# A change to a kernel

A Trainium2 kernel in raw Bass. Each change is traced through the code before it is run; then its result is given, and at the end why.

## The inputs

From the reference program:

~~~python
kernel_name = 'mk_prb_d1_jaxref_r8_e9d5bd'
_drawn_inputs = setup_inputs
def setup_inputs(seed: int=0):
    np.random.seed(seed)
    _w = jnp.asarray
    def _L0_attn_setup():
        import jax, jax.numpy as jnp
        import numpy as np
        EMB, KDIM, B, S = (128, 64, 8, 256)
        key = jax.random.key(seed)
        kx, kq, kk, kv1, kv2 = jax.random.split(key, 5)
        def xavier(k, shape):
            fan_in, fan_out = shape
            lim = (6.0 / (fan_in + fan_out)) ** 0.5
            return jax.random.uniform(k, shape, jnp.float32, -lim, lim)
        return {'x': jax.random.normal(kx, (B, S, EMB), jnp.float32), 'w_q': xavier(kq, (EMB, KDIM)), 'w_k': xavier(kk, (EMB, KDIM)), 'w_v1': xavier(kv1, (EMB, KDIM)), 'w_v2': xavier(kv2, (KDIM, EMB))}
    _L0_attn_in = _L0_attn_setup()
    def _L0_ffn_setup():
        import jax, jax.numpy as jnp
        import numpy as np
        E = 16
        H = 128
        F = 256
        TOP_K = 1
        B, S = (2, 128)
        key = jax.random.key(seed)
        ks = jax.random.split(key, 7)
        s = 0.02
        return {'hidden_states': jax.random.normal(ks[0], (B, S, H), jnp.float32), 'w_router': jax.random.normal(ks[1], (E, H), jnp.float32) * s, 'gate_up_proj': jax.random.normal(ks[2], (E, H, 2 * F), jnp.float32) * s, 'down_proj': jax.random.normal(ks[3], (E, F, H), jnp.float32) * s, 'w_gate': jax.random.normal(ks[4], (F, H), jnp.float32) * s, 'w_up': jax.random.normal(ks[5], (F, H), jnp.float32) * s, 'w_down': jax.random.normal(ks[6], (H, F), jnp.float32) * s}
    _L0_ffn_in = _L0_ffn_setup()
    _d = {'L0_attn_x': _L0_attn_in['x'], 'L0_attn_w_q': _L0_attn_in['w_q'], 'L0_attn_w_k': _L0_attn_in['w_k'], 'L0_attn_w_v1': _L0_attn_in['w_v1'], 'L0_attn_w_v2': _L0_attn_in['w_v2'], 'L0_ffn_w_router': _L0_ffn_in['w_router'], 'L0_ffn_gate_up_proj': _L0_ffn_in['gate_up_proj'], 'L0_ffn_down_proj': _L0_ffn_in['down_proj'], 'L0_ffn_w_gate': _L0_ffn_in['w_gate'], 'L0_ffn_w_up': _L0_ffn_in['w_up'], 'L0_ffn_w_down': _L0_ffn_in['w_down']}
    _x0 = _d['L0_attn_x']
    _d['L0_attn_x'] = jax.random.normal(jax.random.fold_in(jax.random.key(seed), 1), (4, 1024, 128), dtype=_x0.dtype)
    del _x0
    return _d
def setup_inputs(seed=0):
    import zlib
    import numpy as np
    out = dict(_drawn_inputs(seed))
    spreads = {}
    factors = {'L0_ffn_w_router': 8.0,
     'L0_ffn_gate_up_proj': 8.0,
     'L0_ffn_down_proj': 8.0,
     'L0_ffn_w_gate': 6.961,
     'L0_ffn_w_up': 6.905,
     'L0_ffn_w_down': 6.879}
    for name, (base, spread) in spreads.items():
        noise = np.random.default_rng([zlib.crc32(name.encode()), seed]).standard_normal(out[name].shape)
        drawn = base * np.exp(spread * noise) if base else spread * noise
        out[name] = jnp.asarray(drawn.astype(out[name].dtype))
    for name, factor in factors.items():
        out[name] = (out[name] * factor).astype(out[name].dtype)
    return out
~~~

## The kernel

This version passes the check below. Parts that the changes do not touch are left out, as marked.

~~~python
from contextlib import ExitStack
import numpy as np
import concourse.bass as bass
import concourse.mybir as mybir
from concourse.alu_op_type import AluOpType as ALU
ACT = mybir.ActivationFunctionType
AX = mybir.AxisListType
F32 = mybir.dt.float32
F32R = mybir.dt.float32r
BF16 = mybir.dt.bfloat16
I32 = mybir.dt.int32
U32 = mybir.dt.uint32
U16 = mybir.dt.uint16
P = 128
GT = 4
GC = GT * P
EPS = 1e-5
MASKED = -3.0e38
NO_TOKEN = 1 << 20
def build(nc, x, w_small, w_gate_up, w_down, scratch, y_rows, out):
    B, S, EMB = x.shape
    NT = B * S // P
    NG = NT // GT
    BT = S // P
    BG = BT // GT
    NE, FE = w_down.shape[1], w_down.shape[2]
    KD = 64
    FC = FE // P
    NS = scratch.shape[0] // P
    NP = NS // 2
    ID, SCORE, ROW = P, P + 1, P + 2
    VR = KD + NE
    EB = NE // B
# ... lines 34 to 40 left out
    WS = DOWN0 + FC * P
    assert w_small.shape[1] == WS
    STEPS = GT + 2 * GT
    with ExitStack() as ctx:
        top = [(nc.sbuf_base + 31) // 32 * 32]
        def size(shape, dt):
            n = 2 if dt in (BF16, U16) else 4
            for d in shape[1:]:
                n *= d
            return (n + 31) // 32 * 32
        def sb(name, shape, dt=F32):
            t = nc.alloc_sbuf_tensor_at(name, shape, dt, offset=top[0])
            top[0] += size(shape, dt)
            return t
        def overlay(start, parts):
            got = []
            for name, shape, dt in parts:
                got.append(nc.alloc_sbuf_tensor_at(name, shape, dt, offset=start))
                start += size(shape, dt)
            return got, start
# ... lines 61 to 63 left out
        rows = sb("rows", [P, NT, ROW])
        rows_end = top[0]
        qk_all = sb("qk_all", [P, NT * P])
        vr_all = sb("vr_all", [P, NT, VR])
        weh = sb("weh", [P, NE, 2 * FE], F32R)
        we_raw = nc.alloc_sbuf_tensor_at("we_raw", [P, NE, 2 * FE], F32, offset=top[0])
        wel = sb("wel", [P, NE, 2 * FE], F32R)
        wed = sb("wed", [P, NE, FE])
        identf = sb("identf", [P, P])
        wv2 = sb("wv2", [P, P])
        identb = sb("identb", [P, P], BF16)
        causal = sb("causal", [P, P], BF16)
        before = sb("before", [P, P], BF16)
# ... lines 77 to 86 left out
        total, diff, sq, m2, both, var = [sb(f"ln{i}", [P, BT]) for i in range(6)]
# ... lines 88 to 106 left out
        att_start = top[0]
# ... lines 108 to 118 left out
        hot_size = 2 * size([P, BT, NE], F32) + size([P, BT], F32)
        hot_eq, hot_sel, hot_first = a[2 * XB + 2 * FC:]
        c, c_end = overlay(att_start, [(f"prob{i}", [P, (i + 1) * P], F32) for i in PROB_ORDER]
                           + [(f"pt{n}", [P, GC], F32) for n in range(PTS)]
                           + [(f"mixed{g}", [P, GC], F32) for g in range(BG)])
        prob, pt, mixed = [c[PROB_ORDER.index(i)] for i in range(BT)], c[BT:BT + PTS], c[BT + PTS:]
        (rt_over,), b_end = overlay(c_end, [("rt_over", [1, NS, NE], F32)])
        d, d_end = overlay(rows_start, [(f"xeh{q}", [P, 2, P], F32R) for q in range(2)]
                           + [(f"xel{q}", [P, 2, P], F32R) for q in range(2)]
                           + [(f"esg{q}", [P, 2, FE], F32) for q in range(2)]
                           + [(f"eh{q}", [P, 2, FE], F32) for q in range(2)]
                           + [(f"eht{q}", [P, 2, FC, P], F32) for q in range(2)])
        xeh, xel, esg, eh, eht = [d[2 * n:2 * n + 2] for n in range(5)]
# ... lines 132 to 134 left out
        assert max(a_end, b_end, y_end, last_end) <= nc.sbuf_usable_end, (a_end, b_end, y_end, nc.sbuf_usable_end)
        def psum(name, cols):
            return ctx.enter_context(nc.psum_tensor(name, [P, cols], F32))
        big = [psum(f"big{n}", 2 * GC) for n in range(2)]
        mid = [psum(f"mid{n}", GC) for n in range(2)]
        acc = [psum(f"acc{n}", GC) for n in range(2)]
        right = big[1][:, GC:2 * GC]
        def sem(name, n=None):
            if n is None:
                return ctx.enter_context(nc.semaphore(name))
            return [ctx.enter_context(nc.semaphore(f"{name}{i}")) for i in range(n)]
        x_group_loaded = sem("x_group_loaded", 2)
        x_loaded, we_loaded, wed_loaded = sem("x_loaded", B), sem("we_loaded", B), sem("wed_loaded")
        ws_loaded = sem("ws_loaded")
        blanked, scratch_blank = sem("blanked"), sem("scratch_blank")
        const_made, const_step = sem("const_made"), sem("const_step")
        ws_split, ws_hi = sem("ws_split"), sem("ws_hi")
        wv2_loaded = sem("wv2_loaded")
        mixed_kept, mixed_out = sem("mixed_kept", 2), sem("mixed_out", 2)
        last_kept, last_out, left_done = sem("last_kept"), sem("last_out"), sem("left_done")
        ln_step, var_ready, rstd_ready = sem("ln_step"), sem("var_ready"), sem("rstd_ready")
        xn_ready, xt_done = sem("xn_ready", 2), sem("xt_done", 2)
        xt_kept = sem("xt_kept", 2)
        xth_ready, xtl_ready = sem("xth_ready", 2), sem("xtl_ready", 2)
        vr_done, vr_kept = sem("vr_done", 2), sem("vr_kept", 2)
        qk_done, qk_kept = sem("qk_done", 2), sem("qk_kept", 2)
# ... lines 161 to 172 left out
        pt_done, pt_ready, pv_done = sem("pt_done"), sem("pt_ready"), sem("pv_done")
        rden_ready, att_added, out_written = sem("rden_ready"), sem("att_added", 2), sem("out_written")
# ... lines 175 to 180 left out
        y_back, y_summed, last_summed = sem("y_back", 2 * B), sem("y_summed"), sem("last_summed")
# ... lines 182 to 187 left out
        def score_block(i):
            at = (i % 2) * GC if i < GT else 0
            return big[i // 2 if i < GT else i % 2], at
        def weighed(b, g, r):
            if b == B - 1 and g == 1:
                return acc[1][:, 0:P] if r == GT - 1 else big[r // 2][:, r % 2 * GC:r % 2 * GC + P]
            return acc[g][:, r * P:(r + 1) * P]
        def xt_bank(g):
            return g if g < 2 else 0 if g == 2 else 1
        def flat(ap):
            return ap.rearrange("p a b -> p (a b)")
        def spread(ap, n):
            return ap[:, :, None].to_broadcast([ap.shape[0], ap.shape[1], n])
        def repeat(ap, n):
            return ap[:, None, :].to_broadcast([ap.shape[0], n, ap.shape[1]])
        def live(p):
            return 0 <= p < NP
        SENT = [sum(used_tiles for used_tiles in ([2] * (NP - 1) + [1])[r::NY]) for r in range(NY)]
        def rows_at(p):
            return big[0] if isinstance(p, int) and p == 0 else mid[0]
        def used(p):
            return 1 if isinstance(p, int) and p == NP - 1 else 2
        @block.sync
        def _(sp):
            def load_x(b):
                sp.dma_start(res[:, b * BT:(b + 1) * BT, :], x_tiles[:, b * BT:(b + 1) * BT, :]
                             ).then_inc(x_loaded[b], 16)
            def load_x_group(u):
                t = slice(u * GT, (u + 1) * GT)
                sp.dma_start(res[:, t, :], x_tiles[:, t, :]).then_inc(x_group_loaded[u], 16)
# ... lines 218 to 220 left out
            def load_weights(b):
                e = slice(b * EB, (b + 1) * EB)
                sp.dma_start(we_raw[:, e, :], w_gate_up[:, e, :]).then_inc(we_loaded[b], 16)
# ... lines 224 to 232 left out
            def load_raw(b):
                col = b * S
                for half in range(2):
                    at_half = slice(half * KD, (half + 1) * KD)
                    sp.dma_start(q_raw[at_half, :], qk_all[0:KD, bass.ds(col, S)]).then_inc(raw_ready, 16)
                    sp.dma_start(k_raw[b % 2][at_half, :], qk_all[KD:P, bass.ds(col, S)]
                                 ).then_inc(raw_ready, 16)
            def store(t):
                sp.dma_start(out_tiles[:, bass.ds(t, GT), :], res[:, bass.ds(t, GT), :]).then_inc(out_written, 16)
# ... lines 242 to 256 left out
            def load_rows(first_slot, q):
                sp.dma_start(xe[q][:, :, :],
                             scratch[bass.ds(first_slot, 2 * P), :].rearrange("(v p) r -> p v r", p=P)
                             ).then_inc(xe_loaded[q], 16)
            def load_info(n):
                first = n * INFO * P
                sp.dma_start(slot_info[:, n * INFO:(n + 1) * INFO, :],
                             scratch[first:first + INFO * P, ID:ROW].rearrange("(t p) r -> p t r", p=P)
                             ).then_inc(info_loaded[n], 16)
# ... lines 266 to 284 left out
            sp.wait_ge(ey_done, NP)
            for g in READ_ORDER:
                t = slice(g * GT, (g + 1) * GT)
                sp.dma_start(expert_out[:, t, :], y_groups[g]).then_inc(y_back[g], 16)
            for g in range(ON_POOL):
                sp.wait_ge(y_summed, g + 1)
                store(g * GT)
            for g in DVE_ORDER[BG:]:
                sp.wait_ge(last_summed, DVE_ORDER.index(g) + 1)
                store(g * GT)
            sp.wait_ge(att_added[0], FIRST + B)
            store((B - 1) * BT)
            for t0, t1 in LAST_STORES:
                sp.wait_ge(last_added, t1)
                t = slice(NT - GT + t0, NT - GT + t1)
                sp.dma_start(out_tiles[:, t, :], res[:, t, :]).then_inc(out_written, 16)
            sp.wait_ge(out_written, 16 * (B * BG - 1 + len(LAST_STORES)))
            sp.wait_ge(scratch_blank, 16)
        @block.gpsimd
        def _(pool):
# ... lines 305 to 311 left out
            def rsqrt(b, u):
                half = slice(u * GT, (u + 1) * GT)
                t = slice(b % 2 * BT + u * GT, b % 2 * BT + (u + 1) * GT)
                pool.wait_ge(var_ready, b + 2 if b else u + 1)
                pool.tensor_tensor(rstd[:, t], var[:, half], minus_half[:, half], ALU.pow).then_inc(rstd_ready, 1)
            pool.memset(identb[:, :], 0.0).then_inc(const_step, 1)
            pool.memset(causal[:, :], 0.0).then_inc(const_step, 1)
# ... lines 319 to 348 left out
            def weights_lo(t):
                pool.wait_ge(weh_ready, ((t + 1) * LOW_PIECE - 1) // (2 * FE) + 1)
                cols = slice(t * LOW_PIECE, (t + 1) * LOW_PIECE)
                experts = slice(ON_DVE, NE)
                pool.tensor_tensor(flat(wel[:, experts, :])[:, cols], flat(we_raw[:, experts, :])[:, cols],
                                   flat(weh[:, experts, :])[:, cols].bitcast(F32), ALU.subtract
                                   ).then_inc(wel_ready, 1)
# ... lines 356 to 372 left out
            for t in range(NT):
# ... lines 374 to 377 left out
                weights_lo(t)
            def last_keys_hi(first, stop):
                pool.tensor_copy(k_hi[:, first:stop], k_raw[0][:, first:stop]).then_inc(k_hi_pieces, 1)
            def last_keys_lo(first, stop, n):
                pool.wait_ge(k_hi_pieces, n)
                last = pool.tensor_tensor(k_lo[:, first:stop], k_raw[0][:, first:stop],
                                          k_hi[:, first:stop].bitcast(F32), ALU.subtract)
                if first < S // 2 <= stop or stop == S:
                    last.then_inc(k_lo_ready, 1)
            def k_column(n):
                return K_FIRST + n * K_PIECE
# ... lines 389 to 392 left out
            for p in range(NP):
# ... lines 394 to 396 left out
                for t in range(2 * p, 2 * p + used(p)):
                    pool.indirect_dma_start(y_rows, bass.IndirectOffsetOnAxis(ap=slot_info[:, t, 0:1].bitcast(U32), axis=0),
                                            y[p % NY][:, t % 2, :], None, bounds_check=NT * P - 1,
                                            oob_is_err=False).then_inc(y_sent[p % NY], 16)
                    if k_column(t) < S:
                        last_keys_hi(k_column(t), k_column(t + 1))
                    if t and k_column(t - 1) < S:
                        last_keys_lo(k_column(t - 1), k_column(t), t + 1)
            for g in range(ON_POOL):
                t = slice(g * GT, (g + 1) * GT)
                pool.wait_ge(att_added[g % BG], FIRST + g // BG + 1)
                pool.wait_ge(y_back[g], 16)
                pool.tensor_tensor(flat(res[:, t, :]), flat(res[:, t, :]), flat(expert_out[:, t, :]), ALU.add
                                   ).then_inc(y_summed, 1)
        @block.vector
        def _(dve):
            mean_e, m2_e, mean_o, m2_o = (stats[:, :, i] for i in (1, 2, 4, 5))
            def ln_tiles(b, u):
                if u is None:
                    return slice(0, BT), b * (BT + 6) + 6
                return slice(u * GT, (u + 1) * GT), u * (GT + 6)
            def statistics(b, tiles):
                if not (isinstance(b, int) and b == 0):
                    dve.wait_ge(rstd_ready, 2 * b)
                for t in tiles:
                    dve.bn_stats(stats[:, t, :], flat(res[:, bass.ds(b * BT + t, 1), :])
                                 ).then_inc(ln_step, 1)
            def statistics_2(b, u=None):
                t, n0 = ln_tiles(b, u)
                dve.wait_ge(ln_step, n0 + (BT if u is None else GT))
                dve.tensor_tensor(total[:, t], mean_e[:, t], mean_o[:, t], ALU.add).then_inc(ln_step, 1)
                dve.tensor_tensor(diff[:, t], mean_e[:, t], mean_o[:, t], ALU.subtract).then_inc(ln_step, 1)
                dve.tensor_tensor(m2[:, t], m2_e[:, t], m2_o[:, t], ALU.add).then_inc(ln_step, 1)
            def statistics_3(b, u=None):
                t, n0 = ln_tiles(b, u)
                dve.wait_ge(ln_step, n0 + (BT if u is None else GT) + 3)
                if u is None:
                    for n in range(2):
# ... lines 435 to 438 left out
            def statistics_4(b, u=None):
                t, n0 = ln_tiles(b, u)
                dve.wait_ge(ln_step, n0 + (BT if u is None else GT) + 5)
                dve.scalar_tensor_tensor(out=both[:, t], in0=sq[:, t], scalar=P / 4, in1=m2[:, t], op0=ALU.mult,
                                         op1=ALU.add).then_inc(ln_step, 1)
            def statistics_5(b, u=None):
                t, n0 = ln_tiles(b, u)
                dve.wait_ge(ln_step, n0 + (BT if u is None else GT) + 6)
                dve.tensor_scalar(var[:, t], both[:, t], 1.0 / P, EPS, ALU.mult, ALU.add).then_inc(var_ready, 1)
# ... lines 448 to 456 left out
            def xt_lo(g):
                b, u = g // 2, g % 2
                dve.wait_ge(xth_ready[u], b + 1)
                dve.tensor_tensor(xtl[g % XB][:, :], qk_all[:, g * GC:(g + 1) * GC], xth[g % XB][:, :].bitcast(F32), ALU.subtract
                                  ).then_inc(xtl_ready[u], 1)
            def hidden(g, c):
                dve.wait_ge(sg_ready[c], g + 1)
                if g < NG - 1:
                    dve.wait_ge(ffn_done, FIRST + g)
                dve.tensor_tensor((h if g < NG - 1 else h_last)[c][:, :], sg[c][:, :], big[c][:, GC:2 * GC], ALU.mult).then_inc(h_ready[c], 1)
            def add_shared(g):
                b, u = g // 2, g % 2
                dve.wait_ge(ffn_done, FIRST + g + 1)
                r = flat(res[:, bass.ds(g * GT, GT), :])
                dve.tensor_tensor(r, acc[u][:, :], r, ALU.add).then_inc(shared_added[u], 1)
            def top_logit(g):
                b, u = g // 2, g % 2
                dve.wait_ge(vr_kept[u], FIRST + b + 1)
                dve.tensor_reduce(highest[:, bass.ds(g * GT, GT)], vr_all[:, bass.ds(g * GT, GT), KD:VR], AX.X,
                                  ALU.max).then_inc(top_ready, 1)
            def to_score():
                dve.wait_ge(tanh_ready, 1)
                dve.tensor_scalar(rows[:, :, SCORE], score[:, :], 0.5, 0.5, ALU.mult, ALU.add).then_inc(score_ready, 1)
# ... lines 480 to 496 left out
            def group_statistics(u):
                dve.wait_ge(x_group_loaded[u], 16)
                statistics(0, range(u * GT, (u + 1) * GT))
                for part in (statistics_2, statistics_3, statistics_4, statistics_5):
                    part(0, u)
            def batch_statistics(b):
                dve.wait_ge(x_loaded[b], 16)
                statistics(b, range(BT))
                for part in (statistics_2, statistics_3, statistics_4, statistics_5):
                    part(b)
# ... lines 507 to 547 left out
            def weights_lo(e):
                dve.wait_ge(weh_ready, NE - ON_DVE + e + 1)
                dve.tensor_tensor(flat(wel[:, e:e + 1, :]), flat(we_raw[:, e:e + 1, :]),
                                  flat(weh[:, e:e + 1, :]).bitcast(F32), ALU.subtract).then_inc(wel_ready, 1)
            def split_q_lo(b, half):
                cols = slice(half * S // 2, (half + 1) * S // 2)
                dve.wait_ge(q_hi_ready, 2 * b + half + 1)
                dve.scalar_tensor_tensor(out=q_hl[KD:P, cols], in0=q_raw[KD:P, cols], scalar=float(KD) ** -0.5,
                                         in1=q_hl[KD:P, cols].bitcast(F32), op0=ALU.mult, op1=ALU.subtract
                                         ).then_inc(q_lo_ready, 1)
            def split_k_hi(b, half):
                cols = slice(half * S // 2, (half + 1) * S // 2)
                dve.wait_ge(raw_ready, 64 * b + 64)
                dve.wait_ge(s_done, FIRST + b * BT)
                dve.tensor_copy(k_hi[:, cols], k_raw[b % 2][:, cols]).then_inc(k_hi_ready, 1)
            def split_k_lo(b, half):
                cols = slice(half * S // 2, (half + 1) * S // 2)
                dve.wait_ge(k_hi_ready, 2 * (b if b < B - 2 else b - 1) + half + 1)
                dve.tensor_tensor(k_lo[:, cols], k_raw[b % 2][:, cols], k_hi[:, cols].bitcast(F32), ALU.subtract
                                  ).then_inc(k_lo_ready, 1)
            def split_k(b, half):
                split_k_hi(b, half)
                split_k_lo(b, half)
            def sum_tiles(part):
                dve.wait_ge(onehot_ready, B)
                e = slice(part * NE // 2, (part + 1) * NE // 2)
                dve.tensor_tensor_scan(flat(upto_tile[:, e, :]), flat(same_expert[:, e, :]), flat(onehot[:, e, :]),
                                       0.0, ALU.mult, ALU.add).then_inc(tiles_summed, 1)
# ... lines 576 to 586 left out
            def place_tokens():
                dve.wait_ge(ranked, 1)
                dve.tensor_reduce(rt_slots[:, :], mid[0][:, :].rearrange("p (e t) -> p t e", t=NT), AX.X,
                                  ALU.max).then_inc(ranks_used, 1)
                dve.wait_ge(ranks_used, 1)
                dve.tensor_scalar(slot[:, :], rt_slots[:, :], -CHOSEN, None, ALU.add).then_inc(slots_ready, 1)
# ... lines 593 to 642 left out
            weights_lo(2)
            def row_max(b, *tiles):
                for i in tiles:
                    highest_score(b, i)
            def highest_score(b, i):
                dve.wait_ge(s_done, FIRST + b * BT + i + 1)
                buf, at = score_block(i)
                dve.tensor_reduce(negmax[:, i:i + 1], buf[:, at:at + (i + 1) * P], AX.X, ALU.max,
                                  negate=True).then_inc(max_ready, 1)
            def sums(b):
                dve.wait_ge(exp_done, FIRST + b * BT + BT)
                for g in range(BG):
                    dve.wait_ge(att_added[g], FIRST + b)
                dve.reciprocal(rden[:, :], den[:, :]).then_inc(rden_ready, 1)
            def add_returned(g):
                tiles = slice(g * GT, (g + 1) * GT)
                if g < BG * (B - 1):
                    dve.wait_ge(att_added[g % BG], FIRST + g // BG + 1)
                dve.wait_ge(y_back[g], 16)
                dve.tensor_tensor(flat(res[:, tiles, :]), flat(res[:, tiles, :]), flat(expert_out[:, tiles, :]),
                                  ALU.add).then_inc(last_summed, 1)
            def keep_mixed(b, g):
                dve.wait_ge(pv_done, FIRST + b * STEPS + (STEPS if g else GT))
                dve.tensor_copy(mixed[g][:, :], acc[g][:, :]).then_inc(mixed_kept[g], 1)
            def add_attention(b, g):
                if b == B - 1:
                    dve.wait_ge(last_summed, DVE_ORDER.index(b * BG + g) + 1)
                dve.wait_ge(rden_ready, FIRST + b + 1)
                dve.wait_ge(mixed_out[g], b + 1)
                for t in range(GT):
                    r = flat(res[:, b * BT + g * GT + t:b * BT + g * GT + t + 1, :])
                    last = dve.scalar_tensor_tensor(
                        out=r, in0=weighed(b, g, t), scalar=rden[:, g * GT + t:g * GT + t + 1],
                        in1=r, op0=ALU.mult, op1=ALU.add)
                last.then_inc(att_added[g], 1)
            def add_last(t):
                if t == 0:
                    dve.wait_ge(last_summed, DVE_ORDER.index(B * BG - 1) + 1)
                    dve.wait_ge(rden_ready, FIRST + B)
                dve.wait_ge(last_out, t + 1)
                r = flat(res[:, NT - GT + t:NT - GT + t + 1, :])
                dve.scalar_tensor_tensor(out=r, in0=weighed(B - 1, 1, t), scalar=rden[:, GT + t:GT + t + 1],
                                         in1=r, op0=ALU.mult, op1=ALU.add).then_inc(last_added, 1)
            def rows_lo(p, q):
                dve.wait_ge(xeh_ready, p + 1)
                n = used(p)
                dve.tensor_tensor(flat(xel[q][:, 0:n, :]), rows_at(p)[:, 0:n * P],
                                  flat(xeh[q][:, 0:n, :]).bitcast(F32), ALU.subtract).then_inc(xel_ready, 1)
            hidden(NG - 1, 0)
            weights_lo(3)
# ... lines 693 to 726 left out
            def keep_hidden(p, q):
                dve.wait_ge(eht_done, p + 1)
                dve.wait_ge(ey_done, max(p - 1, 0))
                n = used(p)
                dve.tensor_copy(eht[q][:, 0:n, :, :].rearrange("p v c t -> p (v c t)"),
                                mid[1][:, 0:n * FC * P]).then_inc(eht_ready, 1)
# ... lines 733 to 769 left out
            split_k_hi(3, 1)
            row_max(3, 0)
            split_k_lo(3, 1)
            sums(2)
            row_max(3, 1, 2)
            split_q_lo(3, 1)
            row_max(3, 3, 4, 5)
            add_attention(2, 0)
            row_max(3, 6, 7)
            keep_mixed(2, 1)
            add_returned(DVE_ORDER[0])
            add_attention(2, 1)
            add_returned(DVE_ORDER[1])
            sums(3)
            add_returned(DVE_ORDER[2])
            add_returned(DVE_ORDER[3])
            add_attention(3, 0)
            add_last(0)
            add_last(1)
            add_last(2)
            add_last(3)
        @block.scalar
        def _(act):
            def keep_xt(g):
                b, u = g // 2, g % 2
                act.wait_ge(xt_done[u], FIRST + b + 1)
                act.copy(qk_all[:, g * GC:(g + 1) * GC], acc[xt_bank(g)][:, :]).then_inc(xt_kept[u], 1)
            def xt_hi(g):
                b, u = g // 2, g % 2
                act.wait_ge(xt_kept[u], b + 1)
                if g >= XB:
                    act.wait_ge(gu_done[1], g - XB + 1)
                act.copy(xth[g % XB][:, :], qk_all[:, g * GC:(g + 1) * GC]).then_inc(xth_ready[u], 1)
            def keep_logits(g):
                b, u = g // 2, g % 2
                act.wait_ge(vr_done[u], b + 1)
                act.copy(flat(vr_all[:, g * GT:(g + 1) * GT, :]), mid[0][:, 0:GT * VR]).then_inc(vr_kept[u], 1)
            def keep_qk(g):
                b, u = g // 2, g % 2
                act.wait_ge(qk_done[u], b + 1)
                act.copy(qk_all[:, g * GC:(g + 1) * GC], mid[1][:, :]).then_inc(qk_kept[u], 1)
            def gate(g, c):
                act.wait_ge(gu_done[c], g + 1)
                act.wait_ge(h_ready[c], FIRST + g)
                act.activation(sg[c][:, :], big[c][:, 0:GC], ACT.Silu).then_inc(sg_ready[c], 1)
            def score_tanh():
                act.wait_ge(top_ready, NG)
                act.activation(score[:, :], highest[:, :], ACT.Tanh, scale=0.5).then_inc(tanh_ready, 1)
            def weights_hi(e):
                act.wait_ge(we_loaded[e // EB], 16)
                act.copy(flat(weh[:, e:e + 1, :]), flat(we_raw[:, e:e + 1, :])).then_inc(weh_ready, 1)
            def split_q_hi(b, half):
                cols = slice(half * S // 2, (half + 1) * S // 2)
                act.wait_ge(raw_ready, 64 * b + 64)
                act.wait_ge(s_done, FIRST + b * BT)
                act.mul(q_hl[:, cols], q_raw[:, cols], float(KD) ** -0.5).then_inc(q_hi_ready, 1)
            def load_table(function):
                act.activation(table_use[:, :], minus_half[:, 0:1], function)
# ... lines 828 to 899 left out
            def exp(b, *tiles):
                for i in tiles:
                    exponential(b, i)
            def exponential(b, i):
                act.wait_ge(max_ready, b * BT + i + 1)
                if not (isinstance(b, int) and b == 0):
                    act.wait_ge(pt_done, FIRST + (b - 1) * STEPS + (i if i < GT else GT + i) + 1)
                act.wait_ge(rden_ready, FIRST + b)
                buf, at = score_block(i)
                act.activation(prob[i][:, 0:(i + 1) * P], buf[:, at:at + (i + 1) * P], ACT.Exp,
                               bias=negmax[:, i:i + 1], accum_out=den[:, i:i + 1]).then_inc(exp_done, 1)
            def rows_hi(p, q):
                act.wait_ge(xet_done, p + 1)
                n = used(p)
                act.copy(flat(xeh[q][:, 0:n, :]), rows_at(p)[:, 0:n * P]).then_inc(xeh_ready, 1)
            def keep_pt(b, *steps):
                for n in steps:
                    _, c0 = block_of(n)
                    act.wait_ge(pt_done, FIRST + b * STEPS + n + 1)
                    if b or n >= PTS:
                        act.wait_ge(pv_done, FIRST + b * STEPS + n + 1 - PTS)
                    act.copy(pt[n % PTS][:, c0:GC], mid[n % 2][:, c0:GC]).then_inc(pt_ready, 1)
            def keep_mixed(b, g):
                act.wait_ge(pv_done, FIRST + b * STEPS + (STEPS if g else GT))
                act.copy(mixed[g][:, :], acc[g][:, :]).then_inc(mixed_kept[g], 1)
            def keep_last(part):
                if part == 0:
                    act.wait_ge(left_done, 1)
                else:
                    act.wait_ge(pv_done, FIRST + B * STEPS)
                cols = slice(part * GC // 2, (part + 1) * GC // 2)
                act.copy(mixed[1][:, cols], (right if part else acc[1])[:, cols]).then_inc(last_kept, 1)
            exp(0, 0, 1, 2, 3, 4)
            keep_pt(0, 0)
            exp(0, 5)
            keep_pt(0, 1)
            exp(0, 6)
            keep_pt(0, 2)
# ... lines 938 to 969 left out
            def keep_rows(p):
                act.wait_ge(ey_done, p + 1)
                r, sent = p % NY, p // NY
                if sent:
                    act.wait_ge(y_sent[r], 32 * sent)
                n = used(p)
                act.copy(flat(y[r][:, 0:n, :]), acc[0][:, 0:n * P]).then_inc(y_ready, 1)
            def step(p, q):
                if live(p - 2):
                    keep_rows(p - 2)
                expert_gate(p, q)
                rows_hi(p + 2, q)
                if p == 3:
                    split_q_hi(B - 2, 0)
                if p == 5:
                    split_q_hi(B - 2, 1)
# ... lines 986 to 1016 left out
            exp(3, 6)
            keep_pt(3, 0, 1)
            exp(3, 7)
            keep_pt(3, 2, 3)
            keep_mixed(3, 0)
            keep_pt(3, 4, 5, 6, 7, 8, 9, 10, 11)
            keep_last(0)
            keep_last(1)
        @block.tensor
        def _(pe):
            def product(dst, weights, moving):
                (wh, wl), (mh, ml) = weights, moving
                pe.matmul(dst, wh, mh, start=True, stop=False)
                pe.matmul(dst, wh, ml, start=False, stop=False)
                return pe.matmul(dst, wl, mh, start=False, stop=True)
            def small(a0, a1):
                return wsh[:, a0 - QK0:a1 - QK0], wsl[:, a0 - QK0:a1 - QK0]
            def warm_up(n):
                for _ in range(n):
                    pe.transpose(mid[0][:, 0:P], identf[:, :], identf[:, :])
            def transpose_x(g):
                b, u = g // 2, g % 2
                for t in range(GT):
                    pe.wait_ge(xn_ready[u], b * GT + t + 1)
                    last = pe.transpose(acc[xt_bank(g)][:, t * P:(t + 1) * P], rows[:, g * GT + t, 0:P], identf[:, :])
                last.then_inc(xt_done[u], 1)
# ... lines 1043 to 1050 left out
            def project_qk(g):
                b, u = g // 2, g % 2
                pe.wait_ge(xtl_ready[u], b + 1)
                pe.wait_ge(qk_kept[1 - u], FIRST + b + u)
                product(mid[1][:, :], small(QK0, QK0 + P), (xth[g % XB][:, :], xtl[g % XB][:, :])
                        ).then_inc(qk_done[u], 1)
# ... lines 1057 to 1064 left out
            def down_half(g, half):
                b, u = g // 2, g % 2
                if half == 0:
                    pe.wait_ge(shared_added[u], FIRST + b)
                    for c in range(FC):
                        pe.wait_ge(h_ready[c], FIRST + g + 1)
                for t in range(half * GT // 2, (half + 1) * GT // 2):
                    for c in range(FC):
                        cols = slice(t * P, (t + 1) * P)
                        last = pe.matmul(acc[u][:, cols], (h if g < NG - 1 else h_last)[c][:, cols],
                                         ws_raw[:, DOWN0 + c * P:DOWN0 + (c + 1) * P], start=c == 0,
                                         stop=c == FC - 1)
                if half:
                    last.then_inc(ffn_done, 1)
            def down(g, between=None):
                down_half(g, 0)
                if between:
                    between()
                down_half(g, 1)
# ... lines 1084 to 1117 left out
            def count():
                pe.wait_ge(const_made, CONSTS)
                pe.wait_ge(tiles_summed, 2)
                pe.wait_ge(vr_kept[1], FIRST + B)
                pe.matmul(mid[0][:, 0:NE], onesb[:, :], upto_tile[:, :, NT - 1], start=True, stop=True
                          ).then_inc(counted, 1)
            def rank():
                pe.wait_ge(starts_step, 4)
                pe.matmul(mid[0][:, :], before[:, :], flat(onehot[:, :, :]), start=True, stop=False)
                pe.matmul(mid[0][:, :], onesb[:, :], flat(upto_tile[:, :, :]), start=False, stop=False)
                pe.matmul(mid[0][:, :], chosen[:, :], flat(onehot[:, :, :]), start=False, stop=False)
                pe.matmul(mid[0][:, :], per_row[:, :], spread(starts_b[:, :], NT), start=False, stop=True
                          ).then_inc(ranked, 1)
# ... lines 1131 to 1144 left out
            def experts(p, q):
                if q == 0:
                    word[0] = pe.value_load(words[0:1, bass.ds(p // 2, 1)])
                e = [pe.snap((word[0] >> (4 * q + n) * CODE) & (NE - 1)) for n in range(4)]
                return e[:2], e[2:]
# ... lines 1150 to 1161 left out
            def scores(b, *tiles):
                for i in tiles:
                    score(b, i)
            def score(b, i):
# ... lines 1166 to 1170 left out
                if b == B - 2 and i < GT:
                    pe.wait_ge(eh_ready, NP - 1 + i // 2)
                pe.wait_ge(exp_done, FIRST + b * BT + (-1, -1, 0, 0, 2, 4, 5, 6)[i] if b or i > 1 else FIRST)
                buf, at = score_block(i)
                q = q_hl[:, i * P:(i + 1) * P]
# ... lines 1176 to 1183 left out
            def transposes(b, *steps):
                for n in steps:
                    kb, c0 = block_of(n)
                    g = 0 if n < GT else 1
                    if b == 0 and n == 0:
                        pe.wait_ge(ranks_used, 1)
                    pe.wait_ge(pt_ready, FIRST + max(b * STEPS + n - 1, 0))
                    if b == 1 and n == LATER + 1:
                        pe.wait_ge(xel_ready, NP)
                    if b == 1 and n == LATER + 2:
                        pe.wait_ge(eht_ready, NP)
                    for r in range(c0 // P, GT):
                        pe.wait_ge(exp_done, FIRST + b * BT + g * GT + r + 1)
                        last = pe.transpose(mid[n % 2][:, r * P:(r + 1) * P],
                                            prob[g * GT + r][:, kb * P:(kb + 1) * P], identf[:, :])
                    last.then_inc(pt_done, 1)
            def weigh(b, *steps):
                for n in steps:
                    kb, c0 = block_of(n)
                    g = 0 if n < GT else 1
                    if kb == 0:
                        pe.wait_ge(att_added[g], FIRST + b)
                        if b == 0:
                            pe.wait_ge(shared_added[g], FIRST + B)
                        if b == B - 2:
                            pe.wait_ge(y_ready, NP)
                    pe.wait_ge(pt_ready, FIRST + b * STEPS + n + 1)
                    half = kb % 2 * KD
                    pe.matmul(acc[g][half:half + KD, c0:GC], flat(vr_all[:, b * BT + kb:b * BT + kb + 1, 0:KD]),
                              pt[n % PTS][:, c0:GC], start=kb < 2, stop=True, skip_group_check=True
                              ).then_inc(pv_done, 1)
            def weigh_last(side, *steps):
                for n in steps:
                    kb, c0 = block_of(n)
                    if kb == 0 and side == 0:
                        pe.wait_ge(att_added[1], FIRST + B - 1)
                    pe.wait_ge(pt_ready, FIRST + (B - 1) * STEPS + n + 1)
                    half = kb % 2 * KD
                    first, stop = (c0, GC // 2) if side == 0 else (max(c0, GC // 2), GC)
                    dst = acc[1][half:half + KD, first:stop] if side == 0 else right[half:half + KD, first:stop]
                    last = pe.matmul(dst, flat(vr_all[:, (B - 1) * BT + kb:(B - 1) * BT + kb + 1, 0:KD]),
                                     pt[n % PTS][:, first:stop], start=kb < 2, stop=True, skip_group_check=True)
                    if side:
                        last.then_inc(pv_done, 1)
                    elif n == 2 * GT + 1:
                        last.then_inc(left_done, 1)
            def to_output(b, g, r):
                keys = KD if g == 0 and r == 0 else P
                return pe.matmul(weighed(b, g, r), mixed[g][0:keys, r * P:(r + 1) * P], wv2[0:keys, :], start=True,
                                 stop=True, skip_group_check=True)
            def outputs(b, g):
                if b == 0 and g == 0:
                    pe.wait_ge(wv2_loaded, 16)
                pe.wait_ge(mixed_kept[g], b + 1)
                for r in range(GT):
                    last = to_output(b, g, r)
                last.then_inc(mixed_out[g], 1)
            def last_output(r):
                pe.wait_ge(last_kept, r // 2 + 1)
                to_output(B - 1, 1, r).then_inc(last_out, 1)
            down_half(NG - 2, 0)
            scores(0, 0, 1)
            down_half(NG - 2, 1)
            scores(0, 2, 3, 4)
            down_half(NG - 1, 0)
# ... lines 1249 to 1289 left out
            def gate_up(p, q, v, e):
                if v == 0:
                    pe.wait_ge(xel_ready, p + 1)
                    pe.wait_ge(eh_ready, max(p - 1, 0))
                w = [flat(m[:, bass.ds(e[v], 1), :]) for m in (weh, wel)]
                product(big[q][:, v * GC:(v + 1) * GC], (xeh[q][:, v, :], xel[q][:, v, :]), w
                        ).then_inc(egu_done, 1)
# ... lines 1297 to 1382 left out
            transposes(2, 10, 11)
            scores(3, 7)
            transposes(3, 0)
            weigh(2, 8, 9)
            transposes(3, 1)
            weigh(2, 10, 11)
            weigh(3, 0, 1)
            transposes(3, 2)
            outputs(2, 1)
            transposes(3, 3, 4)
            weigh(3, 2, 3)
            transposes(3, 5)
            outputs(3, 0)
            transposes(3, 6, 7)
            weigh_last(0, 4, 5)
            weigh_last(1, 4, 5)
            transposes(3, 8, 9)
            weigh_last(0, 6, 7)
            weigh_last(1, 6, 7)
            transposes(3, 10, 11)
            weigh_last(0, 8, 9)
            weigh_last(1, 8, 9, 10, 11)
            last_output(0)
            last_output(1)
            last_output(2)
            last_output(3)
CONSTS = 14
LOW_PIECE = 64
PIECES = 32
ON_DVE = 12
LAST_STORES = ((0, GT - 1), (GT - 1, GT))
PTS = 4
PROB_ORDER = (0, 1, 2, 7, 3, 4, 5, 6)
XB = 3
CHOSEN = float(1 << 20)
ROUND = float(1 << 30)
CODE = 4
NY = 5
INFO = 8
K_FIRST, K_PIECE = 376, 18
ON_POOL = 4
READ_ORDER = (0, 6, 1, 7, 2, 4, 3, 5)
DVE_ORDER = (6, 7, 4, 5)
FLY = 4
LATER = 7
FIRST = 1
def block_of(n):
    kb = n if n < GT else n - GT
    return kb, (kb if n < GT else max(kb - GT, 0)) * P
def kernel(L0_attn_x, L0_attn_w_q, L0_attn_w_k, L0_attn_w_v1, L0_attn_w_v2, L0_ffn_w_router,
# ... lines 1433 to 1436 left out
    F = L0_ffn_w_down.shape[1]
    E = L0_ffn_down_proj.shape[0]
# ... lines 1439 to 1450 left out
    args = [nc.dram_tensor(n, a.shape, F32, kind="ExternalInput").ap() for n, a in arrays.items()]
    scratch = nc.dram_tensor("scratch", (slot_tiles * P, P + 2), F32, kind="Internal").ap()
    y_rows = nc.dram_tensor("y_rows", (n_tokens, P), F32, kind="Internal").ap()
    out = nc.dram_tensor("out", x.shape, F32, kind="ExternalOutput").ap()
# ... lines 1455 to 1457 left out
~~~

## The check

Each version is built for the chip and then run in the instruction-level simulator with its race detector on. The run must end, and the outputs must be finite and agree with the reference within bounds. A version can fail by a data race, a semaphore race, a deadlock, NaN or inf, wrong values, a read of memory that it has not written, or a refusal by the build. The simulator fills memory that was never written with NaN and refuses most reads of bytes that still belong to an earlier tile.

## Change 1, to the kernel above

~~~diff
--- before.py
+++ after.py
@@ -67,6 +67,7 @@
         vr_all = sb("vr_all", [P, NT, VR])
         weh = sb("weh", [P, NE, 2 * FE], F32R)
         we_raw = nc.alloc_sbuf_tensor_at("we_raw", [P, NE, 2 * FE], F32, offset=top[0])
+        wel_start = top[0]
         wel = sb("wel", [P, NE, 2 * FE], F32R)
         wed = sb("wed", [P, NE, FE])
         identf = sb("identf", [P, P])
@@ -122,6 +123,10 @@
                            + [(f"pt{n}", [P, GC], F32) for n in range(PTS)]
                            + [(f"mixed{g}", [P, GC], F32) for g in range(BG)])
         prob, pt, mixed = [c[PROB_ORDER.index(i)] for i in range(BT)], c[BT:BT + PTS], c[BT + PTS:]
+        pth, _ = overlay(att_start + sum(size([P, (i + 1) * P], F32) for i in PROB_ORDER),
+                         [(f"pth{n}", [P, GC], F32R) for n in range(PTS)])
+        v, _ = overlay(wel_start, [("v_hl", [P, BT, P], F32R)] + [(f"ptl{n}", [P, GC], F32R) for n in range(PTS)])
+        v_hl, ptl = v[0], v[1:]
         (rt_over,), b_end = overlay(c_end, [("rt_over", [1, NS, NE], F32)])
         d, d_end = overlay(rows_start, [(f"xeh{q}", [P, 2, P], F32R) for q in range(2)]
                            + [(f"xel{q}", [P, 2, P], F32R) for q in range(2)]
@@ -138,7 +143,6 @@
         big = [psum(f"big{n}", 2 * GC) for n in range(2)]
         mid = [psum(f"mid{n}", GC) for n in range(2)]
         acc = [psum(f"acc{n}", GC) for n in range(2)]
-        right = big[1][:, GC:2 * GC]
         def sem(name, n=None):
             if n is None:
                 return ctx.enter_context(nc.semaphore(name))
@@ -151,7 +155,8 @@
         ws_split, ws_hi = sem("ws_split"), sem("ws_hi")
         wv2_loaded = sem("wv2_loaded")
         mixed_kept, mixed_out = sem("mixed_kept", 2), sem("mixed_out", 2)
-        last_kept, last_out, left_done = sem("last_kept"), sem("last_out"), sem("left_done")
+        last_kept, last_out = sem("last_kept"), sem("last_out")
+        v_hi_ready, v_lo_ready, ptl_ready = sem("v_hi_ready"), sem("v_lo_ready"), sem("ptl_ready")
         ln_step, var_ready, rstd_ready = sem("ln_step"), sem("var_ready"), sem("rstd_ready")
         xn_ready, xt_done = sem("xn_ready", 2), sem("xt_done", 2)
         xt_kept = sem("xt_kept", 2)
@@ -194,6 +199,10 @@
             return acc[g][:, r * P:(r + 1) * P]
         def xt_bank(g):
             return g if g < 2 else 0 if g == 2 else 1
+        def pt_bank(b, n):
+            if b == B - 1 and n >= GT and n % PTS >= 2:
+                return big[0][:, n % PTS % 2 * GC:(n % PTS % 2 + 1) * GC]
+            return mid[n % 2]
         def flat(ap):
             return ap.rearrange("p a b -> p (a b)")
         def spread(ap, n):
@@ -288,9 +297,6 @@
                 sp.dma_start(expert_out[:, t, :], y_groups[g]).then_inc(y_back[g], 16)
             for g in range(ON_POOL):
                 sp.wait_ge(y_summed, g + 1)
-                store(g * GT)
-            for g in DVE_ORDER[BG:]:
-                sp.wait_ge(last_summed, DVE_ORDER.index(g) + 1)
                 store(g * GT)
             sp.wait_ge(att_added[0], FIRST + B)
             store((B - 1) * BT)
@@ -402,6 +408,11 @@
                         last_keys_hi(k_column(t), k_column(t + 1))
                     if t and k_column(t - 1) < S:
                         last_keys_lo(k_column(t - 1), k_column(t), t + 1)
+            v_last = vr_all[:, (B - 1) * BT:B * BT, 0:KD]
+            pool.tensor_copy(v_hl[:, :, 0:KD], v_last).then_inc(v_hi_ready, 1)
+            pool.wait_ge(v_hi_ready, 1)
+            pool.tensor_tensor(v_hl[:, :, KD:P], v_last, v_hl[:, :, 0:KD].bitcast(F32), ALU.subtract
+                               ).then_inc(v_lo_ready, 1)
             for g in range(ON_POOL):
                 t = slice(g * GT, (g + 1) * GT)
                 pool.wait_ge(att_added[g % BG], FIRST + g // BG + 1)
@@ -661,6 +672,14 @@
                 dve.wait_ge(y_back[g], 16)
                 dve.tensor_tensor(flat(res[:, tiles, :]), flat(res[:, tiles, :]), flat(expert_out[:, tiles, :]),
                                   ALU.add).then_inc(last_summed, 1)
+            def pt_lo(*steps):
+                for n in steps:
+                    _, c0 = block_of(n)
+                    dve.wait_ge(pt_ready, FIRST + (B - 1) * STEPS + n + 1)
+                    if n >= PTS:
+                        dve.wait_ge(pv_done, FIRST + (B - 1) * STEPS + n + 1 - PTS)
+                    dve.tensor_tensor(ptl[n % PTS][:, c0:GC], pt_bank(B - 1, n)[:, c0:GC],
+                                      pth[n % PTS][:, c0:GC].bitcast(F32), ALU.subtract).then_inc(ptl_ready, 1)
             def keep_mixed(b, g):
                 dve.wait_ge(pv_done, FIRST + b * STEPS + (STEPS if g else GT))
                 dve.tensor_copy(mixed[g][:, :], acc[g][:, :]).then_inc(mixed_kept[g], 1)
@@ -773,17 +792,21 @@
             sums(2)
             row_max(3, 1, 2)
             split_q_lo(3, 1)
-            row_max(3, 3, 4, 5)
+            row_max(3, 3)
+            add_returned(DVE_ORDER[0])
+            row_max(3, 4, 5)
             add_attention(2, 0)
             row_max(3, 6, 7)
+            pt_lo(0, 1)
             keep_mixed(2, 1)
-            add_returned(DVE_ORDER[0])
+            pt_lo(2, 3)
+            add_returned(DVE_ORDER[1])
             add_attention(2, 1)
-            add_returned(DVE_ORDER[1])
+            pt_lo(4)
             sums(3)
-            add_returned(DVE_ORDER[2])
-            add_returned(DVE_ORDER[3])
+            pt_lo(5, 6, 7)
             add_attention(3, 0)
+            pt_lo(8, 9, 10, 11)
             add_last(0)
             add_last(1)
             add_last(2)
@@ -918,17 +941,15 @@
                     act.wait_ge(pt_done, FIRST + b * STEPS + n + 1)
                     if b or n >= PTS:
                         act.wait_ge(pv_done, FIRST + b * STEPS + n + 1 - PTS)
-                    act.copy(pt[n % PTS][:, c0:GC], mid[n % 2][:, c0:GC]).then_inc(pt_ready, 1)
+                    kept = pth if b == B - 1 else pt
+                    act.copy(kept[n % PTS][:, c0:GC], pt_bank(b, n)[:, c0:GC]).then_inc(pt_ready, 1)
             def keep_mixed(b, g):
                 act.wait_ge(pv_done, FIRST + b * STEPS + (STEPS if g else GT))
                 act.copy(mixed[g][:, :], acc[g][:, :]).then_inc(mixed_kept[g], 1)
             def keep_last(part):
-                if part == 0:
-                    act.wait_ge(left_done, 1)
-                else:
-                    act.wait_ge(pv_done, FIRST + B * STEPS)
+                act.wait_ge(pv_done, FIRST + B * STEPS)
                 cols = slice(part * GC // 2, (part + 1) * GC // 2)
-                act.copy(mixed[1][:, cols], (right if part else acc[1])[:, cols]).then_inc(last_kept, 1)
+                act.copy(mixed[1][:, cols], acc[1][:, cols]).then_inc(last_kept, 1)
             exp(0, 0, 1, 2, 3, 4)
             keep_pt(0, 0)
             exp(0, 5)
@@ -1192,9 +1213,11 @@
                         pe.wait_ge(xel_ready, NP)
                     if b == 1 and n == LATER + 2:
                         pe.wait_ge(eht_ready, NP)
+                    if b == B - 1 and n >= 2:
+                        pe.wait_ge(ptl_ready, n - 3 if n >= 2 * GT else min(n, GT + 1) - 1)
                     for r in range(c0 // P, GT):
                         pe.wait_ge(exp_done, FIRST + b * BT + g * GT + r + 1)
-                        last = pe.transpose(mid[n % 2][:, r * P:(r + 1) * P],
+                        last = pe.transpose(pt_bank(b, n)[:, r * P:(r + 1) * P],
                                             prob[g * GT + r][:, kb * P:(kb + 1) * P], identf[:, :])
                     last.then_inc(pt_done, 1)
             def weigh(b, *steps):
@@ -1212,23 +1235,23 @@
                     pe.matmul(acc[g][half:half + KD, c0:GC], flat(vr_all[:, b * BT + kb:b * BT + kb + 1, 0:KD]),
                               pt[n % PTS][:, c0:GC], start=kb < 2, stop=True, skip_group_check=True
                               ).then_inc(pv_done, 1)
-            def weigh_last(side, *steps):
+            def weigh_last(*steps):
                 for n in steps:
                     kb, c0 = block_of(n)
-                    if kb == 0 and side == 0:
-                        pe.wait_ge(att_added[1], FIRST + B - 1)
+                    g = 0 if n < GT else 1
+                    dst = acc[g][:, c0:GC]
+                    if kb == 0:
+                        pe.wait_ge(att_added[g], FIRST + B - 1)
+                    if n == 0:
+                        pe.wait_ge(v_lo_ready, 1)
                     pe.wait_ge(pt_ready, FIRST + (B - 1) * STEPS + n + 1)
-                    half = kb % 2 * KD
-                    first, stop = (c0, GC // 2) if side == 0 else (max(c0, GC // 2), GC)
-                    dst = acc[1][half:half + KD, first:stop] if side == 0 else right[half:half + KD, first:stop]
-                    last = pe.matmul(dst, flat(vr_all[:, (B - 1) * BT + kb:(B - 1) * BT + kb + 1, 0:KD]),
-                                     pt[n % PTS][:, first:stop], start=kb < 2, stop=True, skip_group_check=True)
-                    if side:
-                        last.then_inc(pv_done, 1)
-                    elif n == 2 * GT + 1:
-                        last.then_inc(left_done, 1)
+                    pe.matmul(dst, v_hl[:, kb, :], pth[n % PTS][:, c0:GC], start=kb == 0, stop=False,
+                              skip_group_check=True)
+                    pe.wait_ge(ptl_ready, n + 1)
+                    pe.matmul(dst, v_hl[:, kb, :], ptl[n % PTS][:, c0:GC], start=False, stop=True,
+                              skip_group_check=True).then_inc(pv_done, 1)
             def to_output(b, g, r):
-                keys = KD if g == 0 and r == 0 else P
+                keys = KD if b < B - 1 and g == 0 and r == 0 else P
                 return pe.matmul(weighed(b, g, r), mixed[g][0:keys, r * P:(r + 1) * P], wv2[0:keys, :], start=True,
                                  stop=True, skip_group_check=True)
             def outputs(b, g):
@@ -1386,22 +1409,19 @@
             weigh(2, 8, 9)
             transposes(3, 1)
             weigh(2, 10, 11)
-            weigh(3, 0, 1)
+            weigh_last(0, 1)
             transposes(3, 2)
             outputs(2, 1)
             transposes(3, 3, 4)
-            weigh(3, 2, 3)
+            weigh_last(2, 3)
             transposes(3, 5)
             outputs(3, 0)
             transposes(3, 6, 7)
-            weigh_last(0, 4, 5)
-            weigh_last(1, 4, 5)
+            weigh_last(4, 5)
             transposes(3, 8, 9)
-            weigh_last(0, 6, 7)
-            weigh_last(1, 6, 7)
+            weigh_last(6, 7)
             transposes(3, 10, 11)
-            weigh_last(0, 8, 9)
-            weigh_last(1, 8, 9, 10, 11)
+            weigh_last(8, 9, 10, 11)
             last_output(0)
             last_output(1)
             last_output(2)
@@ -1420,9 +1440,9 @@
 NY = 5
 INFO = 8
 K_FIRST, K_PIECE = 376, 18
-ON_POOL = 4
+ON_POOL = 6
 READ_ORDER = (0, 6, 1, 7, 2, 4, 3, 5)
-DVE_ORDER = (6, 7, 4, 5)
+DVE_ORDER = (6, 7)
 FLY = 4
 LATER = 7
 FIRST = 1
~~~

### Trace

1. The diff, hunk by hunk.
   - `wel_start` records the offset shared by `we_raw` and `wel`.
   - `pth` (4 x [P,512] F32R) is placed after the `prob` tiles. `v_hl` ([P,8,128] F32R) and `ptl` (4 x [P,512] F32R) are placed at `wel_start`.
   - `right` and `left_done` go. `v_hi_ready`, `v_lo_ready` and `ptl_ready` come.
   - `pt_bank` sends steps 6, 7, 10 and 11 of batch 3 to the two banks of `big[0]`.
   - SP: the stores waiting on `last_summed` go. `ON_POOL` is 6 and `DVE_ORDER` is (6, 7).
   - Pool splits V of batch 3 into `v_hl`.
   - DVE gains `pt_lo` and a new tail order.
   - ACT: `keep_pt` writes `pth` for batch 3, and `keep_last` reads `acc[1]`.
   - PE: `transposes` waits on `ptl_ready`, `weigh_last` is rewritten, `to_output` uses P keys for batch 3, and the tail order changes.

2. Constants: NT=32, BT=8, BG=2, B=4, STEPS=12, NE=16, FE=256.

3. Memory. `pth` starts at `att_start` plus the eight `prob` sizes, exactly where `pt` starts, with equal sizes, so `pth[n]` is `pt[n]`. `v_hl` takes 4096 bytes and `ptl` 4 x 2048, so 12288 in all. `wel` has 16*512*4 = 32768 bytes, so both fit inside it. The total space does not grow. The lines placing `expert_out` and `y` (among 132-134 and other omitted ranges) are left out; whether either shares `wel` is not visible.

4. Is `wel` still being read when `v_hl` is written? Pool writes it after the loop over `p`, whose indirect DMAs read `y`. The printed producer is `keep_rows`, which does `act.wait_ge(ey_done, p + 1)` before `y_ready`; Pool's own wait lies in 394-396, left out. The last expert product follows every `gate_up` on PE, and the Trainium skill states that matmuls complete in program order. For `ptl`, DVE waits on `pt_ready` of batch 3. That follows ACT's copy of a PE transpose issued after all the `gate_up` work, so it closes on printed lines.

5. Who writes `v_hl` before PE reads it? Pool copies `vr_all[:, 24:32, 0:64]` into columns 0:64, waits `v_hi_ready` 1, and subtracts into 64:128. PE does `pe.wait_ge(v_lo_ready, 1)` at n=0. Pool touches SBUF only, and the F32R output with an F32 bitcast operand matches `last_keys_lo` in form. All eight key blocks are filled.

6. The arithmetic. `weigh_last` gives M=128: partitions 0-63 hold V_hi times the probabilities and 64-127 hold V_lo times them. The moving operands are `pth` and then `ptl`, so all four products are summed once `to_output` contracts over 128 keys. This needs `wv2` to hold the same weights in both halves. The old `weigh` put odd key blocks in the upper half with the same `wv2[0:keys, :]`, so the halves must be equal. With `keys` at P for batch 3 and r=0, are partitions 64-127 of columns 0:128 written? Step 0 writes all 128 partitions and all 512 columns, so yes.

7. Accumulation bits. `start=kb == 0` covers the full bank at c0=0 for n=0 and n=4; all others use False. Within n=0..3 PE also runs `outputs(2, 1)`, which writes `acc[1]`, and transposes in `mid`. Within n=4..11 on `acc[1]`, it runs only transposes in `big[0]` and `mid`. No second start lands in an open bank. `outputs(3, 0)` reuses `acc[0]` only after `mixed_kept[0]` reaches 4.

8. Transposed banks are now read twice, by ACT and by DVE. DVE's `pt_lo(n)` waits `pt_ready` FIRST+36+n+1, so ACT has finished reading the bank. The reuse waits on `ptl_ready` are:
   - n=2 needs 1 (step 0 done), n=3 needs 2, n=4 needs 3, n=5 needs 4;
   - n=6 and n=7 need 4, with first use of `big[0]`;
   - n=8 needs 5 (step 4, `mid[0]`), n=9 needs 6, n=10 needs 7 (step 6), n=11 needs 8 (step 7).
   Each equals the index of the bank's last user plus one. n=0 and n=1 follow batch 2 steps 10 and 11 by `pt_ready` FIRST+35 and FIRST+36.

9. Can step 6 overwrite scores in `big[0]`? Score blocks 4 and 6 lie there. Step 6's first transpose waits only for exp 4. However, step 4, earlier on PE, loops r to 3 and waits `exp_done` FIRST+24+8, so all eight exponentials are done. Each exponential waited `max_ready`, so DVE's reads are over too.

10. Slots of `pth` and `ptl`. ACT's `keep_pt(3, n)` waits `pv_done` FIRST+36+n-3. For n=0 that is FIRST+33, batch 2 step 8, the reader of `pt[0]`. For n=4 it is FIRST+37, the second product of step 0; that product waited `ptl_ready` 1, so DVE has also finished reading `pth[0]`. `pt_lo` has the same wait from n=4 on; for n<4 `ptl` is first use.

11. Deadlock, following the tail.
   - `weigh_last(0)` needs `att_added[0]` FIRST+3, which is `add_attention(2, 0)`, before `row_max(3, 6, 7)` on DVE. It also needs `ptl_ready` 1, from `pt_lo(0)` after `row_max`; scores 7 is issued earlier on PE.
   - DVE's `keep_mixed(2, 1)` needs `pv_done` FIRST+36, from `weigh(2, 10, 11)`, ahead of `weigh_last` on PE.
   - `outputs(2, 1)` needs that copy; DVE reaches it after `pt_lo(1)`, which needs only transpose 1 and its ACT copy.
   - Transpose 4 needs `ptl_ready` 3. ACT does exp 7, then copy 2, with `pv_done` FIRST+35 already there.
   - `weigh_last(4)` needs `att_added[1]` FIRST+3. `add_attention(2, 1)` needs `mixed_out[1]` 3, already given, and `add_returned(7)`, which waits only `y_back[7]`.
   - `sums(3)` needs exp 7 and both batch 2 additions, all earlier.
   - `add_attention(3, 0)`, before `pt_lo(8)`, needs `mixed_out[0]` 4 from `outputs(3, 0)`, which PE issues before transposes 6. `last_summed` 1 comes from group 6.
   - Transpose 11 needs `ptl_ready` 8, and the last products need 9 to 12. ACT copy 11 needs `pv_done` FIRST+44, from `weigh_last(7)`, issued before transpose 10.
   No cycle appears.

12. The ending. `keep_last` waits `pv_done` FIRST+48 and reads `acc[1]`. `last_output(0)` and `(1)` write `big[0]`, where DVE read steps 10 and 11; PE already waited `ptl_ready` 12. `last_output(3)` writes `acc[1]` after `last_kept` 2, when both ACT reads are over.

13. Moved sums. Pool now handles groups 4 and 5: `att_added[0]` and `[1]` at FIRST+3, then `y_back[4]` and `[5]`. SP stores 6+1+2 = 9, and `out_written` waits 16*(7+2) = 144, so the counts agree. `add_last(0)` waits `last_summed` 2, which groups 6 and 7 supply.

14. Operands. `pt_lo` has one PSUM input and one SBUF input on VectorE, within the Trainium skill's limit of one PSUM tensor input. The products have both operands F32R, with 128 to 512 moving columns, inside a bank.

15. Weighing: no printed line gives a fault. The riskiest access is the second read of the transposed banks against PE's reuse, closed by `pe.wait_ge(ptl_ready, n - 3 if n >= 2 * GT else min(n, GT + 1) - 1)`. What remains open is an omitted overlay on `wel`. The forecast is a pass.

Verdict before the run: it passes the check (chance of passing: 85 in 100).

### Result

The version passed the check. It also gave the right result on a Trainium2 chip.

## Why change 1 passed

A near version failed with a data race:

~~~text
PsumBankConflict: PSUM bank conflict (core 0): Activation READ(acc1) and the earlier DVE READ(acc1) both use PSUM bank 7, partitions 0-31, and nothing orders them: the earlier instruction is DVE instruction #359 and engine Activation is only synchronized with DVE instructions through #358.
Prior Instruction I-1587 : DVE TensorCopy wait:S[pv_done]>=49 out=[dt.float32@mixed1_134_set+256:[[512, 128], [1, 256]]] in=[dt.float32@acc1_set+256:[[512, 128], [1, 256]]]  update:S[last_kept1]++1
Current Instruction I-2267 : ACT TensorCopy wait:S[pv_done]>=49 out=[dt.float32@mixed1_134_set:[[512, 128], [1, 256]]] in=[dt.float32@acc1_set:[[512, 128], [1, 256]]]  update:S[last_kept0]++1
~~~

From that version to this one:

~~~diff
--- before.py
+++ after.py
@@ -156,5 +156,5 @@
         wv2_loaded = sem("wv2_loaded")
         mixed_kept, mixed_out = sem("mixed_kept", 2), sem("mixed_out", 2)
-        last_kept, last_out = sem("last_kept", 2), sem("last_out")
+        last_kept, last_out = sem("last_kept"), sem("last_out")
         v_hi_ready, v_lo_ready, ptl_ready = sem("v_hi_ready"), sem("v_lo_ready"), sem("ptl_ready")
         ln_step, var_ready, rstd_ready = sem("ln_step"), sem("var_ready"), sem("rstd_ready")
@@ -681,7 +681,4 @@
                     dve.tensor_tensor(ptl[n % PTS][:, c0:GC], pt_bank(B - 1, n)[:, c0:GC],
                                       pth[n % PTS][:, c0:GC].bitcast(F32), ALU.subtract).then_inc(ptl_ready, 1)
-            def keep_right():
-                dve.wait_ge(pv_done, FIRST + B * STEPS)
-                dve.tensor_copy(mixed[1][:, GC // 2:GC], acc[1][:, GC // 2:GC]).then_inc(last_kept[1], 1)
             def keep_mixed(b, g):
                 dve.wait_ge(pv_done, FIRST + b * STEPS + (STEPS if g else GT))
@@ -811,5 +808,4 @@
             add_attention(3, 0)
             pt_lo(8, 9, 10, 11)
-            keep_right()
             add_last(0)
             add_last(1)
@@ -951,7 +947,8 @@
                 act.wait_ge(pv_done, FIRST + b * STEPS + (STEPS if g else GT))
                 act.copy(mixed[g][:, :], acc[g][:, :]).then_inc(mixed_kept[g], 1)
-            def keep_left():
+            def keep_last(part):
                 act.wait_ge(pv_done, FIRST + B * STEPS)
-                act.copy(mixed[1][:, 0:GC // 2], acc[1][:, 0:GC // 2]).then_inc(last_kept[0], 1)
+                cols = slice(part * GC // 2, (part + 1) * GC // 2)
+                act.copy(mixed[1][:, cols], acc[1][:, cols]).then_inc(last_kept, 1)
             exp(0, 0, 1, 2, 3, 4)
             keep_pt(0, 0)
@@ -1045,5 +1042,6 @@
             keep_mixed(3, 0)
             keep_pt(3, 4, 5, 6, 7, 8, 9, 10, 11)
-            keep_left()
+            keep_last(0)
+            keep_last(1)
         @block.tensor
         def _(pe):
@@ -1265,5 +1263,5 @@
                 last.then_inc(mixed_out[g], 1)
             def last_output(r):
-                pe.wait_ge(last_kept[r // 2], 1)
+                pe.wait_ge(last_kept, r // 2 + 1)
                 to_output(B - 1, 1, r).then_inc(last_out, 1)
             down_half(NG - 2, 0)
~~~

The riskiest place is the final evacuation of `acc[1]`, now one PSUM bank holding both column halves. The change drops `right`, so the halves no longer lie in two banks. Both copies stay on ACT: `keep_last(0)` then `keep_last(1)`, each after `act.wait_ge(pv_done, FIRST + B * STEPS)`. One engine makes both reads; the Trainium skill says ScalarE's queue is strict FIFO.

The near version gave the right half to DVE in `keep_right()`. Its message names the pair: DVE I-1587 and ACT I-2267 both wait `S[pv_done]>=49`, read `acc1` in bank 7, and nothing orders them. The columns differ (`+256`), yet bank and partitions match. The deciding rule comes from the message and the Trainium skill's PSUM page: two engines may not access one bank and quadrant at once, reads against reads included.

The transposed banks also have two readers, but `pt_lo` waits `pt_ready` for the same step, so DVE reads after ACT's copy. PE's `ptl_ready` wait then guards each reuse. `last_output(3)` overwrites `acc[1]` only after `last_kept` 2, after both copies. Both increments of the single `last_kept` come from ACT, in order.

The trace in hindsight. The forecast was right. Steps 8 and 12 carry it. Step 8 orders DVE's read of each transposed bank after ACT's, while step 12 notes that `keep_last` reads `acc[1]` and calls both reads ACT's. It never says that keeping both halves on one engine is what avoids the conflict.

Step 8, "Each equals the index of the bank's last user plus one", is false for n=6 and n=7: both need 4, which covers step 3, a user of `mid[1]`, while their `big[0]` was last used by scores. Step 9, "Score blocks 4 and 6 lie there", omits blocks 0 and 1; "waits only for exp 4" omits `pt_ready` FIRST+41 and `ptl_ready` 4.

Steps 3 and 4 left open the omitted placement and Pool's wait; the simulator run reported no fault there. Step 6 inferred `wv2`'s halves; the correct outputs support it.

To carry over. When a change merges results from two PSUM banks into one, check that every reader of one quadrant of that bank is on one engine or ordered by a semaphore; disjoint columns do not separate a ScalarE read from a VectorE read.
